# Layer norm, cross attention and capacity-limited top-two mixture of experts

A Trainium2 kernel in raw Bass, and a series of changes to it. Each change is traced through the code, then its result is given.

The kernel walks 4096 tokens in eight groups of 512, two groups per loop trip, with buffers indexed by `u` alternating between the groups. The sync engine issues every DMA, gpsimd normalises the attention input rows and takes the second and third bf16 parts of `qf` and `kf`, and the tensor engine computes projections, scores and weighted sums in PSUM. The scalar engine takes exponentials and copies the query and key projections out, with their first bf16 parts, while the vector engine does row statistics, maxima, quotients and the top-two choice of experts. After the last group the picks are counted per expert, and every engine loads a flag; if an expert is within capacity, a second loop over the eight groups adds the expert outputs to `out`. Counting semaphores order the engines, and `Chain` puts a wait between dependent instructions on one engine.

## The inputs

The reference program's inputs, by name, type and shape:

~~~text
x: float32 [64, 64, 128]
ctx_1024: float32 [64, 64, 128]
L0_xattn_Wq: float32 [128, 128]
L0_xattn_bq: float32 [128]
L0_xattn_Wk: float32 [128, 128]
L0_xattn_bk: float32 [128]
L0_xattn_Wv: float32 [128, 128]
L0_xattn_bv: float32 [128]
L0_xattn_Wo: float32 [128, 128]
L0_xattn_bo: float32 [128]
L0_ffn_gate_w: float32 [8, 128]
L0_ffn_W1: float32 [8, 128, 128]
L0_ffn_b1: float32 [8, 128]
L0_ffn_W2: float32 [8, 128, 128]
L0_ffn_b2: float32 [8, 128]
~~~

## The kernel

This version passes the check below.

~~~python
from contextlib import ExitStack
import concourse.bass as bass
from concourse import mybir
F32 = mybir.dt.float32
BF16 = mybir.dt.bfloat16
I32 = mybir.dt.int32
ALU = mybir.AluOpType
ACT = mybir.ActivationFunctionType
AX = mybir.AxisListType
B, S, D = 64, 64, 128
H, DK = 16, 8
E = 8
TOK = B * S
P = 128
GT = 512
GB = GT // S
G = TOK // GT
NT = GT // P
PAIRS = H // 2
CAP = int(1.25 * TOK / E)
EPS = 1e-5
SCALE = DK ** -0.5
PARTS = 3
PRODUCTS = [(0, 0), (0, 1), (1, 0), (1, 1), (0, 2), (2, 0)]
ROWS = len(PRODUCTS) * 2 * DK
SHIFT_ROWS = 2 * PARTS
DX = D + E
ORDER = [0, 2, 4, 6, 1, 3, 5, 7]
HALF = PAIRS // 2
SPREADS = 16 * len(PRODUCTS)
W_Q, W_K, W_V, W_OT, W_ON = 0, D, 2 * D, 3 * D, 3 * D + DX
W_G = W_ON + D
W_BIAS = W_G + E
W_COLS = W_BIAS + 4
C_IDENT, C_CENTRE, C_ONES = 0, DX, DX + D
C_DESC = C_ONES + 64
C_MASK = C_DESC + NT * E
C_COLS = C_MASK + 2
class Chain:
    def __init__(self, eng, sem, base):
        self.eng, self.sem, self.base, self.n = eng, sem, base, 0
    def link(self, ins):
        ins.then_inc(self.sem, 1)
        self.n += 1
        self.eng.wait_ge(self.sem, self.base + self.n)
def build(nc, x_nat, x_t, ctx_t, weights, consts, shift_ones, ident_b, w1, w2, b1_t, b2_rows, out):
    ctx = ExitStack()
    with ctx:
        def sb(name, shape, dt=F32):
            return ctx.enter_context(nc.sbuf_tensor(name, shape, dt))
        def ps(name):
            return ctx.enter_context(nc.psum_tensor(name, [P, 512], F32))
        def sem(name):
            return ctx.enter_context(nc.semaphore(name))
        wts = sb("wts", [P, W_COLS])
        cst = sb("cst", [P, C_COLS])
        identb = sb("identb", [P, P], BF16)
        onesb = sb("onesb", [P, P], BF16)
        bv_wide = sb("bv_wide", [P, P])
        bo_wide = sb("bo_wide", [P, P])
        bias_row = sb("bias_row", [P, DX])
        xin = [sb(f"xin{i}", [P, NT, D]) for i in range(2)]
        ctxT = [sb(f"ctxT{i}", [P, GT]) for i in range(2)]
        xT = [sb(f"xT{i}", [P, GT]) for i in range(2)]
        stats1 = sb("stats1", [P, NT, 6])
        after_stats = sb("after_stats", [P, 1])
        mv1 = sb("mv1", [P, NT, 2])
        var1 = sb("var1", [P, NT])
        r1 = sb("r1", [P, NT])
        power = sb("power", [P, NT])
        xn = sb("xn", [P, NT, D])
        xnT = sb("xnT", [P, GT])
        qf = sb("qf", [P, GT])
        kf = sb("kf", [P, GT])
        rest_q = sb("rest_q", [P, GT])
        rest_k = sb("rest_k", [P, GT])
        qp = sb("qp", [P, PARTS, GT], BF16)
        kp = sb("kp", [P, PARTS, GT], BF16)
        Qs = [sb(f"Qs{i}", [P, PAIRS, GT], BF16) for i in range(2)]
        Kn = sb("Kn", [ROWS, PAIRS, GT], BF16)
        Ks = [sb(f"Ks{i}", [P, PAIRS, GB, 2, S], BF16) for i in range(2)]
        neg_max = sb("neg_max", [P, NT, H])
        neg_rest = sb("neg_rest", [P, NT, H])
        neg_parts = sb("neg_parts", [P, NT, P], BF16)
        shiftT = sb("shiftT", [H * PARTS, GT], BF16)
        probs = sb("probs", [P, PAIRS, GT])
        Vs = [sb(f"Vs{i}", [P, GB, PAIRS, 32]) for i in range(2)]
        inv_den = sb("inv_den", [P, GT])
        attnT = sb("attnT", [P, GT])
        x1 = [sb(f"x1_{i}", [P, NT, DX]) for i in range(2)]
        stats2 = sb("stats2", [P, NT, 6])
        mv2 = sb("mv2", [P, NT, 2])
        var2 = sb("var2", [P, NT])
        r2 = sb("r2", [P, NT])
        top = sb("top", [P, 4, NT])
        ga = sb("ga", [P, NT, E])
        gb = sb("gb", [P, NT, E])
        first = sb("first", [P, NT, E])
        gc = sb("gc", [P, NT, E])
        logits = sb("logits", [P, G * NT * E])
        picked = sb("picked", [P, G * NT * E], BF16)
        counts = sb("counts", [P, E])
        keep = sb("keep", [P, E])
        any_keep = sb("any_keep", [P, 1])
        any_keep_i = sb("any_keep_i", [P, 1], I32)
        w1s = sb("w1s", [P, E, D])
        w2s = sb("w2s", [P, E, D])
        b1s = sb("b1s", [P, E])
        b2s = sb("b2s", [1, E, D])
        one_row = sb("one_row", [1, P])
        xe = sb("xe", [P, NT, D])
        xe_n = sb("xe_n", [P, NT, D])
        xeT = sb("xeT", [P, GT])
        hidden = [sb(f"hidden{i}", [P, GT]) for i in range(2)]
        comb = sb("comb", [P, NT, E])
        esum = sb("esum", [P, NT])
        st = [ps("st0"), ps("st1")]
        sc = [ps("sc0"), ps("sc1")]
        o_ps = ps("o_ps")
        den_ps = ps("den_ps")
        xb = [ps("xb0"), ps("xb1")]
        w_in = sem("w_in")
        c_in = sem("c_in")
        ones_in = [sem("ones_in0"), sem("ones_in1")]
        x_in = [sem("x_in0"), sem("x_in1")]
        ctx_in = [sem("ctx_in0"), sem("ctx_in1")]
        xt_in = [sem("xt_in0"), sem("xt_in1")]
        q_in = [sem("q_in0"), sem("q_in1")]
        k_in = sem("k_in")
        k_blocks = sem("k_blocks")
        shift_in = sem("shift_in")
        k_out = sem("k_out")
        q_out = sem("q_out")
        stored = [sem("stored0"), sem("stored1")]
        setup_dve = sem("setup_dve")
        setup_pe = sem("setup_pe")
        vs_zero = sem("vs_zero")
        ln1_chain = sem("ln1_chain")
        ln1_done = sem("ln1_done")
        power_set = sem("power_set")
        r1_done = sem("r1_done")
        xn_done = sem("xn_done")
        xnT_mm = sem("xnT_mm")
        xnT_done = sem("xnT_done")
        k_mm = sem("k_mm")
        k_copied = sem("k_copied")
        q_mm = sem("q_mm")
        q_copied = sem("q_copied")
        k_chain = sem("k_chain")
        q_chain = sem("q_chain")
        k_parts = sem("k_parts")
        q_parts = sem("q_parts")
        v_mm = sem("v_mm")
        v_done = sem("v_done")
        s_mm = sem("s_mm")
        max_done = sem("max_done")
        neg_chain = sem("neg_chain")
        neg_zero = sem("neg_zero")
        neg_done = sem("neg_done")
        shift_mm = sem("shift_mm")
        shift_copied = sem("shift_copied")
        st_mm = sem("st_mm")
        exp_done = sem("exp_done")
        half_mm = sem("half_mm")
        norm_chain = sem("norm_chain")
        norm_done = sem("norm_done")
        mix_mm = sem("mix_mm")
        x1_done = sem("x1_done")
        gate_chain = sem("gate_chain")
        gates_done = sem("gates_done")
        count_mm = sem("count_mm")
        count_chain = sem("count_chain")
        keep_known = sem("keep_known")
        ew_in = sem("ew_in")
        xe_in = sem("xe_in")
        e_chain = sem("e_chain")
        var2_done = sem("var2_done")
        r2_done = sem("r2_done")
        xe_done = sem("xe_done")
        xeT_mm = sem("xeT_mm")
        xeT_done = sem("xeT_done")
        hid_mm = sem("hid_mm")
        hid_done = sem("hid_done")
        y_mm = sem("y_mm")
        y_added = sem("y_added")
        e_exp = sem("e_exp")
        e_sub = sem("e_sub")
        e_stored = sem("e_stored")
        ident = cst[:, C_IDENT:C_IDENT + P]
        rhs_x = cst[:, C_IDENT:C_IDENT + DX]
        rhs_attn = wts[:, W_OT:W_OT + DX]
        desc = cst[:, C_DESC:C_DESC + NT * E].rearrange("p (t e) -> p t e", e=E)
        x_dram = x_nat.rearrange("(g t p) d -> g p t d", t=NT, p=P)
        out_dram = out.rearrange("(g t p) d -> g p t d", t=NT, p=P)
        def wide(col):
            return col.unsqueeze(2).to_broadcast([P, NT, E])
        q_scratch, k_scratch = ([nc.dram_tensor(f"{n}_scratch{i}", (P, PARTS, GT), BF16, kind="Internal").ap()
                                 for i in range(2)] for n in "qk")
        q_rows = [s.rearrange("(p r) c n -> r p c n", r=2 * DK) for s in q_scratch]
        k_rows = [s.rearrange("(p r) c n -> r p c n", r=2 * DK) for s in k_scratch]
        block = ctx.enter_context(nc.Block())
        def nr(i, u):
            return i * 2 + u
        @block.sync
        def _(sp):
            def load_inputs(i, u, free=True):
                g = nr(i, u)
                if free:
                    sp.wait_ge(xn_done, g - 1)
                sp.dma_start(xin[u][:], x_dram[g]).then_inc(x_in[u], 16)
                if free:
                    sp.wait_ge(v_mm, g - 1)
                sp.dma_start(ctxT[u][:], ctx_t[g]).then_inc(ctx_in[u], 16)
            def load_xt(i, u, free=True):
                g = nr(i, u)
                if free:
                    sp.wait_ge(mix_mm, 2 * (g - 1))
                sp.dma_start(xT[u][:], x_t[g]).then_inc(xt_in[u], 16)
            def spread(i, u):
                g = nr(i, u)
                sp.wait_ge(k_parts, g + 1)
                sp.dma_start(k_scratch[u], kp[:]).then_inc(k_out, 16)
                sp.wait_ge(q_parts, g + 1)
                sp.dma_start(q_scratch[u], qp[:]).then_inc(q_out, 16)
                sp.wait_ge(k_out, 16 * (g + 1))
                sp.wait_ge(k_blocks, g)
                for t, (_, part) in enumerate(PRODUCTS):
                    row = 2 * t * DK
                    sp.dma_start(Kn[row:row + 2 * DK, :, :], k_rows[u][:, :, part, :]).then_inc(k_in, 16)
                sp.wait_ge(q_out, 16 * (g + 1))
                for t, (part, _) in enumerate(PRODUCTS):
                    row = 2 * t * DK
                    sp.dma_start(Qs[u][row:row + 2 * DK, :, :], q_rows[u][:, :, part, :]).then_inc(q_in[u], 16)
            def shift_rows(i, u):
                g = nr(i, u)
                sp.wait_ge(shift_copied, g + 1)
                for p in range(PAIRS):
                    sp.dma_start(Qs[u][ROWS:ROWS + SHIFT_ROWS, p, :],
                                 shiftT[p * SHIFT_ROWS:(p + 1) * SHIFT_ROWS, :]).then_inc(shift_in, 16)
            def store(i, u):
                g = nr(i, u)
                sp.wait_ge(x1_done, 2 * (g + 1))
                sp.dma_start(out_dram[g], x1[u][:, :, 0:D]).then_inc(stored[u], 16)
            sp.dma_start(ctxT[0][:], ctx_t[0]).then_inc(ctx_in[0], 16)
            sp.dma_start(wts[:], weights).then_inc(w_in, 16)
            sp.dma_start(xin[0][:], x_dram[0]).then_inc(x_in[0], 16)
            sp.dma_start(cst[:], consts).then_inc(c_in, 16)
            sp.dma_start(identb[:], ident_b).then_inc(c_in, 16)
            for u in range(2):
                sp.dma_start(Ks[u][ROWS:ROWS + SHIFT_ROWS, :, :, :, :], shift_ones).then_inc(ones_in[u], 16)
            load_inputs(0, 1, free=False)
            load_xt(0, 0, free=False)
            spread(0, 0)
            shift_rows(0, 0)
            spread(0, 1)
            with sp.Fori(0, G // 2 - 1) as i:
                load_inputs(i + 1, 0)
                sp.wait_ge(mix_mm, 4 * i)
                sp.dma_start(xT[1][:], x_t[nr(i, 1)]).then_inc(xt_in[1], 16)
                shift_rows(i, 1)
                store(i, 0)
                spread(i + 1, 0)
                load_inputs(i + 1, 1)
                load_xt(i + 1, 0)
                shift_rows(i + 1, 0)
                store(i, 1)
                spread(i + 1, 1)
            last = G // 2 - 1
            load_xt(last, 1)
            shift_rows(last, 1)
            store(last, 0)
            store(last, 1)
            for u in range(2):
                sp.wait_ge(stored[u], 16 * (G // 2))
            sp.wait_ge(keep_known, 1)
            go = sp.value_load(any_keep_i[0:1, 0:1], min_val=0, max_val=1)
            with sp.If(go > 0):
                for dst, src in ((w1s[:], w1), (w2s[:], w2), (b1s[:], b1_t), (b2s[:], b2_rows)):
                    sp.dma_start(dst, src).then_inc(ew_in, 16)
                with sp.Fori(0, G) as g:
                    sp.wait_ge(e_stored, 16 * g)
                    sp.dma_start(xe[:], out_dram[g]).then_inc(xe_in, 16)
                    sp.wait_ge(y_added, NT * E * (g + 1))
                    sp.dma_start(out_dram[g], xe[:]).then_inc(e_stored, 16)
                sp.wait_ge(e_stored, 16 * G)
        @block.gpsimd
        def _(pool):
            def normalise(i, u):
                g = nr(i, u)
                pool.wait_ge(ln1_done, g + 1)
                pool.wait_ge(xnT_mm, g)
                inverse_root(var1, r1, r1_done)
                pool.wait_ge(power_set, 1)
                pool.wait_ge(r1_done, g + 1)
                for t in range(NT):
                    last = pool.tensor_scalar(xn[:, t, :], xin[u][:, t, :], mv1[:, t, 0:1], r1[:, t:t + 1],
                                              ALU.subtract, ALU.mult)
                last.then_inc(xn_done, 1)
            def inverse_root(var, r, done):
                pool.tensor_tensor(r[:, :], var[:, :], power[:, :], ALU.pow).then_inc(done, 1)
            def parts(i, u, copied, full, rest, pieces, chain_sem, done):
                g = nr(i, u)
                pool.wait_ge(copied, 2 * (g + 1))
                c = Chain(pool, chain_sem, g)
                pool.tensor_tensor(rest[:, :], full[:, :], pieces[:, 0, :], ALU.subtract)
                c.link(pool.tensor_tensor(pieces[:, 1, :], full[:, :], pieces[:, 0, :], ALU.subtract))
                pool.tensor_tensor(pieces[:, 2, :], rest[:, :], pieces[:, 1, :], ALU.subtract).then_inc(done, 1)
            def parts_k(i, u):
                parts(i, u, k_copied, kf, rest_k, kp, k_chain, k_parts)
            def parts_q(i, u):
                parts(i, u, q_copied, qf, rest_q, qp, q_chain, q_parts)
            pool.memset(power[:, :], -0.5).then_inc(power_set, 1)
            pool.wait_ge(power_set, 1)
            normalise(0, 0)
            parts_k(0, 0)
            parts_q(0, 0)
            for u in range(2):
                pool.memset(Vs[u][:], 0.0).then_inc(vs_zero, 1)
            normalise(0, 1)
            parts_k(0, 1)
            parts_q(0, 1)
            with pool.Fori(0, G // 2 - 1) as i:
                for u in range(2):
                    normalise(i + 1, u)
                    parts_k(i + 1, u)
                    parts_q(i + 1, u)
            pool.wait_ge(keep_known, 1)
            go = pool.value_load(any_keep_i[0:1, 0:1], min_val=0, max_val=1)
            with pool.If(go > 0):
                with pool.Fori(0, G) as g:
                    pool.wait_ge(var2_done, g + 1)
                    inverse_root(var2, r2, r2_done)
        @block.scalar
        def _(act):
            def copy_xnT(i, u):
                act.wait_ge(xnT_mm, nr(i, u) + 1)
                act.activation(xnT[:, :], xb[1][:, :], ACT.Copy).then_inc(xnT_done, 1)
            def copy_k(i, u, free=True):
                g = nr(i, u)
                act.wait_ge(k_mm, g + 1)
                bias = wts[:, W_BIAS + 1:W_BIAS + 2]
                if free:
                    act.wait_ge(k_parts, g)
                act.activation(kf[:, :], xb[0][:, :], ACT.Identity, bias=bias).then_inc(k_copied, 1)
                if free:
                    act.wait_ge(k_out, 16 * g)
                act.activation(kp[:, 0, :], xb[0][:, :], ACT.Identity, bias=bias).then_inc(k_copied, 1)
            def copy_q(i, u, free=True):
                g = nr(i, u)
                act.wait_ge(q_mm, g + 1)
                bias = wts[:, W_BIAS:W_BIAS + 1]
                if free:
                    act.wait_ge(q_parts, g)
                act.activation(qf[:, :], xb[0][:, :], ACT.Identity, bias=bias).then_inc(q_copied, 1)
                if free:
                    act.wait_ge(q_out, 16 * g)
                act.activation(qp[:, 0, :], xb[0][:, :], ACT.Identity, bias=bias).then_inc(q_copied, 1)
            def exps(i, u, s):
                g = nr(i, u)
                if s == 0:
                    act.wait_ge(half_mm, 2 * g)
                act.wait_ge(st_mm, PAIRS * g + s + 1)
                act.activation(probs[:, ORDER[s], :], st[s % 2][:, :], ACT.Exp, scale=SCALE).then_inc(exp_done, 1)
            copy_k(0, 0, free=False)
            copy_xnT(0, 0)
            copy_q(0, 0, free=False)
            copy_k(0, 1)
            copy_xnT(0, 1)
            copy_q(0, 1)
            def step(i, u, ahead=True):
                for s in range(7):
                    exps(i, u, s)
                if ahead:
                    copy_xnT(i + 1, u)
                exps(i, u, 7)
                if ahead:
                    copy_k(i + 1, u)
                    copy_q(i + 1, u)
            with act.Fori(0, G // 2 - 1) as i:
                step(i, 0)
                step(i, 1)
            step(G // 2 - 1, 0, ahead=False)
            step(G // 2 - 1, 1, ahead=False)
            act.wait_ge(keep_known, 1)
            go = act.value_load(any_keep_i[0:1, 0:1], min_val=0, max_val=1)
            with act.If(go > 0):
                act.wait_ge(ew_in, 64)
                with act.Fori(0, G) as g:
                    act.wait_ge(e_sub, g + 1)
                    act.activation(comb[:], ga[:], ACT.Exp).then_inc(e_exp, 1)
                    act.wait_ge(xeT_mm, g + 1)
                    act.activation(xeT[:, :], xb[1][:, :], ACT.Copy).then_inc(xeT_done, 1)
                    for e in range(E):
                        act.wait_ge(hid_mm, E * g + e + 1)
                        act.activation(hidden[e % 2][:, :], xb[0][:, :], ACT.Relu,
                                       bias=b1s[:, e:e + 1]).then_inc(hid_done, 1)
        @block.vector
        def _(dve):
            def row_stats(chain, stats, mv, var, rows):
                for t in range(NT):
                    ins = dve.bn_stats(stats[:, t, :], rows[:, t, 0:D])
                chain.link(ins)
                dve.memset(after_stats[:, :], 0.0)
                for t in range(NT):
                    ins = dve.bn_aggr(mv[:, t, :], stats[:, t, :])
                chain.link(ins)
                return dve.tensor_scalar(var[:, :], mv[:, :, 1], EPS, None, ALU.add)
            def ln1(i, u):
                g = nr(i, u)
                dve.wait_ge(x_in[u], 16 * (i + 1))
                dve.wait_ge(xn_done, g)
                c = Chain(dve, ln1_chain, 2 * g)
                row_stats(c, stats1, mv1, var1, xin[u]).then_inc(ln1_done, 1)
            def copy_v(i, u):
                g = nr(i, u)
                dve.wait_ge(v_mm, g + 1)
                for hh in range(2):
                    rows = slice(hh * S, (hh + 1) * S)
                    src = xb[0][rows, :].rearrange("k (b j q d) -> k (b j) q d", b=GB, q=2, d=DK)
                    for q in range(2):
                        col = q * 2 * DK + hh * DK
                        dst = Vs[u][rows, :, q::2, col:col + DK]
                        last = dve.tensor_copy(dst.rearrange("k b j d -> k b j d"),
                                               src[:, :, q, :].rearrange("k (b j) d -> k b j d", b=GB))
                last.then_inc(v_done, 1)
            def block_k(i, u, free=True):
                g = nr(i, u)
                dve.wait_ge(k_in, SPREADS * (g + 1))
                if free:
                    dve.wait_ge(st_mm, PAIRS * (g - 1))
                for hh in range(2):
                    last = dve.tensor_scalar(Ks[u][0:ROWS, :, :, hh, :],
                                             Kn[:, :, :].rearrange("r p (b k) -> r p b k", k=S),
                                             cst[0:ROWS, C_MASK + hh:C_MASK + hh + 1], None, ALU.mult)
                last.then_inc(k_blocks, 1)
            def row_max(i, u, t):
                dve.wait_ge(s_mm, NT * nr(i, u) + t + 1)
                for n in range(2):
                    last = dve.tensor_reduce(neg_max[:, t, 8 * n:8 * n + 8],
                                             sc[n][:, :].rearrange("q (h k) -> q h k", k=S), AX.X, ALU.max,
                                             negate=True)
                last.then_inc(max_done, 1)
            def neg_part(n):
                return neg_parts[:, :, 0:H * PARTS].rearrange("q t (h r) -> q t h r", r=PARTS)[:, :, :, n]
            def shift_parts(i, u):
                g = nr(i, u)
                dve.wait_ge(max_done, NT * (g + 1))
                c = Chain(dve, neg_chain, 2 * g)
                c.link(dve.tensor_copy(neg_part(0), neg_max[:]))
                dve.tensor_tensor(neg_rest[:], neg_max[:], neg_part(0), ALU.subtract)
                c.link(dve.tensor_tensor(neg_part(1), neg_max[:], neg_part(0), ALU.subtract))
                dve.tensor_tensor(neg_part(2), neg_rest[:], neg_part(1), ALU.subtract).then_inc(neg_done, 1)
            def copy_shift(i, u):
                g = nr(i, u)
                dve.wait_ge(shift_mm, g + 1)
                dve.wait_ge(shift_in, 16 * PAIRS * g)
                dve.tensor_copy(shiftT[:, :], xb[1][0:H * PARTS, 0:GT // 2].bitcast(BF16)).then_inc(shift_copied, 1)
            def quotients(i, u):
                g = nr(i, u)
                dve.wait_ge(half_mm, 2 * (g + 1))
                c = Chain(dve, norm_chain, g)
                c.link(dve.reciprocal(inv_den[:, :], den_ps[:, :]))
                dve.tensor_tensor(attnT[:, :], o_ps[:, :], inv_den[:, :], ALU.mult).then_inc(norm_done, 1)
            def gates(i, u):
                g = nr(i, u)
                dve.wait_ge(stored[u], 16 * i)
                for n in range(2):
                    dve.wait_ge(mix_mm, 2 * g + n + 1)
                    dve.tensor_tensor(x1[u][:, 2 * n:2 * n + 2, :],
                                      sc[n][:, 0:2 * DX].rearrange("p (t d) -> p t d", d=DX),
                                      bias_row[:, :].unsqueeze(1).to_broadcast([P, 2, DX]),
                                      ALU.add).then_inc(x1_done, 1)
                dve.wait_ge(x1_done, 2 * (g + 1))
                c = Chain(dve, gate_chain, 12 * g)
                lo = logits[:, bass.ds(g * (NT * E), NT * E)]
                c.link(dve.tensor_copy(ga[:], x1[u][:, :, D:DX]))
                dve.tensor_copy(lo.rearrange("p (t e) -> p t e", e=E), x1[u][:, :, D:DX])
                pick(c, ga, top[:, 0, :], top[:, 1, :], first)
                c.link(dve.scalar_tensor_tensor(out=gb[:], in0=first[:], scalar=-1e30, in1=ga[:],
                                                op0=ALU.mult, op1=ALU.add))
                pick(c, gb, top[:, 2, :], top[:, 3, :], gc)
                dve.tensor_tensor(picked[:, bass.ds(g * (NT * E), NT * E)], first[:].rearrange("p t e -> p (t e)"),
                                  gc[:].rearrange("p t e -> p (t e)"), ALU.add).then_inc(gates_done, 1)
                assert c.n == 12, c.n
            def pick(c, src, best, lead, chosen):
                c.link(dve.tensor_reduce(best, src[:], AX.X, ALU.max))
                c.link(dve.tensor_tensor(chosen[:], src[:], wide(best), ALU.is_equal))
                c.link(dve.tensor_tensor(chosen[:], chosen[:], desc, ALU.mult))
                c.link(dve.tensor_reduce(lead, chosen[:], AX.X, ALU.max))
                c.link(dve.tensor_tensor(chosen[:], chosen[:], wide(lead), ALU.is_equal))
            dve.wait_ge(w_in, 16)
            ln1(0, 0)
            dve.memset(neg_parts[:], 0.0).then_inc(neg_zero, 1)
            dve.memset(onesb[:], 1.0).then_inc(setup_dve, 1)
            dve.memset(one_row[:], 1.0).then_inc(setup_dve, 1)
            dve.wait_ge(w_in, 16)
            dve.tensor_copy(bv_wide[:], wts[:, W_BIAS + 2:W_BIAS + 3].to_broadcast([P, P])).then_inc(setup_dve, 1)
            dve.tensor_copy(bo_wide[:], wts[:, W_BIAS + 3:W_BIAS + 4].to_broadcast([P, P])).then_inc(setup_dve, 1)
            ln1(0, 1)
            dve.wait_ge(setup_pe, 1)
            dve.tensor_copy(cst[:, C_IDENT + P:C_IDENT + DX], st[0][:, 0:E]).then_inc(setup_dve, 1)
            dve.wait_ge(setup_pe, 2)
            dve.tensor_copy(wts[:, W_OT + D:W_OT + DX], st[1][:, 0:E]).then_inc(setup_dve, 1)
            dve.wait_ge(setup_pe, 3)
            dve.tensor_copy(bias_row[:, :], st[0][:, 0:DX]).then_inc(setup_dve, 1)
            dve.wait_ge(vs_zero, 2)
            copy_v(0, 0)
            dve.wait_ge(c_in, 32)
            block_k(0, 0, free=False)
            for t in range(NT):
                row_max(0, 0, t)
            dve.wait_ge(neg_zero, 1)
            shift_parts(0, 0)
            copy_shift(0, 0)
            def step(i, u, last=False, ahead=True):
                nxt = (i, 1) if u == 0 else (i + 1, 0)
                if not last:
                    copy_v(*nxt)
                if ahead:
                    ln1(i + 1, u)
                if not last:
                    block_k(*nxt)
                    for t in range(NT):
                        row_max(*nxt, t)
                    shift_parts(*nxt)
                    copy_shift(*nxt)
                quotients(i, u)
                gates(i, u)
            with dve.Fori(0, G // 2 - 1) as i:
                step(i, 0)
                step(i, 1)
            step(G // 2 - 1, 0, ahead=False)
            step(G // 2 - 1, 1, last=True, ahead=False)
            dve.wait_ge(count_mm, 1)
            c = Chain(dve, count_chain, 0)
            c.link(dve.tensor_reduce(counts[:, :], st[0][:, 0:G * NT * E].rearrange("p (t e) -> p e t", e=E),
                                     AX.X, ALU.add))
            c.link(dve.tensor_scalar(keep[:, :], counts[:, :], float(CAP), None, ALU.is_le))
            c.link(dve.tensor_reduce(any_keep[:, :], keep[:, :], AX.X, ALU.max))
            dve.tensor_copy(any_keep_i[:, :], any_keep[:, :]).then_inc(keep_known, 1)
            dve.wait_ge(keep_known, 1)
            go = dve.value_load(any_keep_i[0:1, 0:1], min_val=0, max_val=1)
            with dve.If(go > 0):
                with dve.Fori(0, G) as g:
                    mine = bass.ds(g * (NT * E), NT * E)
                    c = Chain(dve, e_chain, 9 * g)
                    dve.wait_ge(xe_in, 16 * (g + 1))
                    row_stats(c, stats2, mv2, var2, xe).then_inc(var2_done, 1)
                    dve.wait_ge(r2_done, g + 1)
                    c.link(dve.tensor_tensor(gb[:], logits[:, mine].rearrange("p (t e) -> p t e", e=E),
                                             wide(r2[:, :]), ALU.mult))
                    c.link(dve.tensor_reduce(top[:, 0, :], gb[:], AX.X, ALU.max))
                    dve.tensor_tensor(ga[:], gb[:], wide(top[:, 0, :]), ALU.subtract).then_inc(e_sub, 1)
                    dve.wait_ge(e_exp, g + 1)
                    c.link(dve.tensor_reduce(esum[:, :], comb[:], AX.X, ALU.add))
                    c.link(dve.reciprocal(esum[:, :], esum[:, :]))
                    c.link(dve.tensor_tensor(comb[:], comb[:], wide(esum[:, :]), ALU.mult))
                    c.link(dve.tensor_tensor(comb[:], comb[:],
                                             picked[:, mine].rearrange("p (t e) -> p t e", e=E), ALU.mult))
                    c.link(dve.tensor_tensor(comb[:], comb[:],
                                             keep[:, :].unsqueeze(1).to_broadcast([P, NT, E]), ALU.mult))
                    assert c.n == 9
                    dve.wait_ge(xeT_mm, g)
                    for t in range(NT):
                        ins = dve.tensor_scalar(xe_n[:, t, :], xe[:, t, :], mv2[:, t, 0:1], r2[:, t:t + 1],
                                                ALU.subtract, ALU.mult)
                    ins.then_inc(xe_done, 1)
                    dve.wait_ge(xe_done, g + 1)
                    for e in range(E):
                        dve.wait_ge(y_mm, E * g + e + 1)
                        if e:
                            dve.wait_ge(y_added, NT * E * g + NT * e)
                        for t in range(NT):
                            dve.scalar_tensor_tensor(out=xe[:, t, :], in0=st[e % 2][:, t * D:(t + 1) * D],
                                                     scalar=comb[:, t, e:e + 1], in1=xe[:, t, :],
                                                     op0=ALU.mult, op1=ALU.add).then_inc(y_added, 1)
        @block.tensor
        def _(pe):
            def k_proj(i, u):
                g = nr(i, u)
                pe.wait_ge(ctx_in[u], 16 * (i + 1))
                pe.matmul(xb[0][:, :], wts[:, W_K:W_K + D], ctxT[u][:, :], start=True, stop=True).then_inc(k_mm, 1)
            def transpose_xn(i, u):
                pe.wait_ge(xn_done, nr(i, u) + 1)
                for t in range(NT):
                    last = pe.transpose(xb[1][:, t * P:(t + 1) * P], xn[:, t, :], ident)
                last.then_inc(xnT_mm, 1)
            def q_proj(i, u):
                g = nr(i, u)
                pe.wait_ge(xnT_done, g + 1)
                pe.wait_ge(k_copied, 2 * (g + 1))
                pe.matmul(xb[0][:, :], wts[:, W_Q:W_Q + D], xnT[:, :], start=True, stop=True).then_inc(q_mm, 1)
            def v_proj(i, u):
                for b in range(GB):
                    for hh in range(2):
                        last = pe.matmul(xb[0][hh * S:(hh + 1) * S, b * 64:(b + 1) * 64],
                                         ctxT[u][:, b * S:(b + 1) * S], wts[:, W_V + hh * 64:W_V + (hh + 1) * 64],
                                         start=True, stop=True)
                last.then_inc(v_mm, 1)
            def scores(i, u, t):
                for b in range(2):
                    for p in range(PAIRS):
                        cols = slice((2 * t + b) * S, (2 * t + b + 1) * S)
                        last = pe.matmul(sc[p // 4][b * S:(b + 1) * S, (p % 4) * P:(p % 4 + 1) * P],
                                         Qs[u][0:ROWS, p, cols], Ks[u][0:ROWS, p, 2 * t + b, :, :], start=True, stop=True)
                last.then_inc(s_mm, 1)
            def transpose_shift(i, u):
                pe.wait_ge(c_in, 32)
                pe.wait_ge(neg_done, nr(i, u) + 1)
                dst = xb[1][:, 0:GT // 2].bitcast(BF16)
                for t in range(NT):
                    last = pe.transpose(dst[:, t * P:(t + 1) * P],
                                        neg_parts[:, t, :], identb[:, :])
                last.then_inc(shift_mm, 1)
            def scores_t(i, u, s):
                g = nr(i, u)
                if s == 0:
                    pe.wait_ge(shift_in, 16 * PAIRS * (g + 1))
                if s >= 2:
                    pe.wait_ge(exp_done, PAIRS * g + s - 1)
                p = ORDER[s]
                for b in range(GB):
                    cols = slice(b * S, (b + 1) * S)
                    last = pe.matmul(st[s % 2][:, cols], Ks[u][0:ROWS + SHIFT_ROWS, p, b, :, :],
                                     Qs[u][0:ROWS + SHIFT_ROWS, p, cols], start=True, stop=True)
                last.then_inc(st_mm, 1)
            def weigh(i, u, half, batches):
                g = nr(i, u)
                if batches[0] == 0:
                    pe.wait_ge(exp_done, PAIRS * g + HALF * (half + 1))
                    if half == 0:
                        pe.wait_ge(norm_done, g)
                        pe.wait_ge(v_done, g + 1)
                for b in batches:
                    for s in range(half * HALF, (half + 1) * HALF):
                        p = ORDER[s]
                        j = p // 2
                        pe.matmul(o_ps[32 * j:32 * j + 32, b * S:(b + 1) * S], Vs[u][:, b, p, :],
                                  probs[:, p, b * S:(b + 1) * S], start=(half == 0 and b == 0),
                                  stop=(half == 1 and b == GB - 1), skip_group_check=True)
            def denominators(i, u, half):
                for s in range(half * HALF, (half + 1) * HALF):
                    p = ORDER[s]
                    j, q = p // 2, p % 2
                    last = pe.matmul(den_ps[32 * j:32 * j + 32, :], cst[:, C_ONES + 32 * q:C_ONES + 32 * q + 32],
                                     probs[:, p, :], start=(half == 0), stop=(half == 1), skip_group_check=True)
                last.then_inc(half_mm, 1)
            def mix(i, u):
                g = nr(i, u)
                pe.wait_ge(norm_done, g + 1)
                pe.wait_ge(xt_in[u], 16 * (i + 1))
                for t in range(NT):
                    dst = sc[t // 2][:, (t % 2) * DX:(t % 2 + 1) * DX]
                    pe.matmul(dst, attnT[:, t * P:(t + 1) * P], rhs_attn, start=True, stop=False)
                    last = pe.matmul(dst, xT[u][:, t * P:(t + 1) * P], rhs_x, start=False, stop=True)
                    if t % 2:
                        last.then_inc(mix_mm, 1)
            pe.wait_ge(w_in, 16)
            k_proj(0, 0)
            pe.wait_ge(c_in, 32)
            pe.matmul(st[0][:, 0:E], cst[:, C_CENTRE:C_CENTRE + P], wts[:, W_G:W_G + E],
                      start=True, stop=True).then_inc(setup_pe, 1)
            transpose_xn(0, 0)
            pe.wait_ge(setup_dve, 5)
            pe.matmul(st[1][:, 0:E], wts[:, W_ON:W_ON + D], cst[:, C_IDENT + P:C_IDENT + DX],
                      start=True, stop=True).then_inc(setup_pe, 1)
            q_proj(0, 0)
            pe.wait_ge(setup_dve, 6)
            pe.matmul(st[0][:, 0:DX], bv_wide[:, :], rhs_attn, start=True, stop=False)
            pe.matmul(st[0][:, 0:DX], bo_wide[:, :], rhs_x, start=False, stop=True).then_inc(setup_pe, 1)
            pe.wait_ge(q_copied, 2)
            v_proj(0, 0)
            pe.wait_ge(v_done, 1)
            k_proj(0, 1)
            transpose_xn(0, 1)
            q_proj(0, 1)
            pe.wait_ge(ones_in[0], 16)
            pe.wait_ge(ones_in[1], 16)
            pe.wait_ge(q_in[0], SPREADS)
            pe.wait_ge(k_blocks, 1)
            for t in range(NT):
                if t:
                    pe.wait_ge(max_done, t)
                scores(0, 0, t)
            transpose_shift(0, 0)
            pe.wait_ge(setup_dve, 7)
            def step(i, u, last=False, ahead=True):
                g = nr(i, u)
                nxt = (i, 1) if u == 0 else (i + 1, 0)
                near, far = range(GB // 2), range(GB // 2, GB)
                scores_t(i, u, 0)
                scores_t(i, u, 1)
                if not last:
                    pe.wait_ge(q_copied, 2 * (g + 2))
                    v_proj(*nxt)
                scores_t(i, u, 2)
                scores_t(i, u, 3)
                weigh(i, u, 0, near)
                scores_t(i, u, 4)
                weigh(i, u, 0, far)
                scores_t(i, u, 5)
                denominators(i, u, 0)
                def next_scores(t):
                    if last:
                        return
                    if t == 0:
                        pe.wait_ge(q_in[nxt[1]], SPREADS * (nxt[0] + 1))
                        pe.wait_ge(k_blocks, g + 2)
                        pe.wait_ge(x1_done, 2 * g)
                    else:
                        pe.wait_ge(max_done, NT * (g + 1) + t)
                    scores(*nxt, t)
                next_scores(0)
                scores_t(i, u, 6)
                next_scores(1)
                if ahead:
                    pe.wait_ge(shift_copied, g + 1)
                    transpose_xn(i + 1, u)
                scores_t(i, u, 7)
                next_scores(2)
                next_scores(3)
                weigh(i, u, 1, near)
                if ahead:
                    pe.wait_ge(v_done, g + 2)
                    k_proj(i + 1, u)
                    pe.wait_ge(xnT_done, g + 3)
                if not last:
                    transpose_shift(*nxt)
                weigh(i, u, 1, far)
                denominators(i, u, 1)
                if ahead:
                    q_proj(i + 1, u)
                if not last:
                    pe.wait_ge(max_done, NT * (g + 2))
                mix(i, u)
            with pe.Fori(0, G // 2 - 1) as i:
                step(i, 0)
                step(i, 1)
            step(G // 2 - 1, 0, ahead=False)
            step(G // 2 - 1, 1, last=True, ahead=False)
            pe.wait_ge(gates_done, G)
            pe.matmul(st[0][:, 0:G * NT * E], onesb[:, :], picked[:, :], start=True, stop=True).then_inc(count_mm, 1)
            pe.wait_ge(keep_known, 1)
            go = pe.value_load(any_keep_i[0:1, 0:1], min_val=0, max_val=1)
            with pe.If(go > 0):
                pe.wait_ge(ew_in, 64)
                with pe.Fori(0, G) as g:
                    pe.wait_ge(xe_done, g + 1)
                    for t in range(NT):
                        ins = pe.transpose(xb[1][:, t * P:(t + 1) * P], xe_n[:, t, :], ident)
                    ins.then_inc(xeT_mm, 1)
                    pe.wait_ge(xeT_done, g + 1)
                    def hid(e):
                        if e:
                            pe.wait_ge(hid_done, E * g + e)
                        pe.matmul(xb[0][:, :], w1s[:, e, :], xeT[:, :], start=True, stop=True).then_inc(hid_mm, 1)
                    hid(0)
                    for e in range(E):
                        pe.wait_ge(hid_done, E * g + e + 1)
                        if e + 1 < E:
                            hid(e + 1)
                        if e >= 2:
                            pe.wait_ge(y_added, NT * E * g + NT * (e - 1))
                        for t in range(NT):
                            dst = st[e % 2][:, t * D:(t + 1) * D]
                            pe.matmul(dst, hidden[e % 2][:, t * P:(t + 1) * P], w2s[:, e, :], start=True, stop=False)
                            ins = pe.matmul(dst, one_row[:, :], b2s[:, e, :], start=False, stop=True)
                        ins.then_inc(y_mm, 1)
def kernel(**inputs):
    import ml_dtypes
    import numpy as np
    import concourse.bacc as bacc
    from concourse.bass_utils import run_bass_kernel_spmd
    a = {k: np.asarray(v) for k, v in inputs.items()}
    x = np.ascontiguousarray(a["x"].reshape(TOK, D))
    ctx = a["ctx_1024"].reshape(TOK, D)
    def by_group(m):
        return np.ascontiguousarray(m.reshape(G, GT, D).transpose(0, 2, 1))
    w = np.zeros((D, W_COLS), np.float32)
    w[:, W_Q:W_Q + D] = a["L0_xattn_Wq"].T
    w[:, W_K:W_K + D] = a["L0_xattn_Wk"].T
    w[:, W_V:W_V + D] = a["L0_xattn_Wv"].reshape(PAIRS, 2, DK, D).transpose(3, 1, 0, 2).reshape(D, D)
    w[:, W_OT:W_OT + D] = a["L0_xattn_Wo"].T
    w[:, W_ON:W_ON + D] = a["L0_xattn_Wo"]
    w[:, W_G:W_G + E] = a["L0_ffn_gate_w"].T
    for n, name in enumerate(("bq", "bk", "bv", "bo")):
        w[:, W_BIAS + n] = a["L0_xattn_" + name]
    c = np.zeros((P, C_COLS), np.float32)
    c[:, C_IDENT:C_IDENT + P] = np.eye(P)
    c[:, C_CENTRE:C_CENTRE + P] = np.eye(P) - 1.0 / D
    for q in range(2):
        for hh in range(2):
            first = C_ONES + 32 * q + 16 * q + 8 * hh
            c[hh * S:(hh + 1) * S, first:first + DK] = 1.0
    c[:, C_DESC:C_DESC + NT * E] = np.tile(np.arange(E, 0, -1), NT)
    for hh in range(2):
        c[:ROWS, C_MASK + hh] = np.arange(ROWS) // DK % 2 == hh
    ones = np.zeros((SHIFT_ROWS, PAIRS, GB, 2, S), ml_dtypes.bfloat16)
    for hh in range(2):
        ones[hh * PARTS:(hh + 1) * PARTS, :, :, hh] = 1.0
    arrays = {
        "x_nat": x, "x_t": by_group(x), "ctx_t": by_group(ctx), "weights": w, "consts": c, "shift_ones": ones,
        "ident_b": np.eye(P).astype(ml_dtypes.bfloat16),
        "w1": np.ascontiguousarray(a["L0_ffn_W1"].transpose(1, 0, 2)),
        "w2": np.ascontiguousarray(a["L0_ffn_W2"].transpose(1, 0, 2)),
        "b1_t": np.ascontiguousarray(a["L0_ffn_b1"].T),
        "b2_rows": np.ascontiguousarray(a["L0_ffn_b2"].reshape(1, E, D)),
    }
    nc = bacc.Bacc("TRN2", target_bir_lowering=False, num_devices=1)
    aps = [nc.dram_tensor(n, v.shape, mybir.dt.from_np(v.dtype), kind="ExternalInput").ap()
           for n, v in arrays.items()]
    out = nc.dram_tensor("out", (TOK, D), F32, kind="ExternalOutput").ap()
    build(nc, *aps, out)
    r = run_bass_kernel_spmd(nc, [arrays], core_ids=[0])
    return r.results[0]["out"].reshape(B, S, D)
~~~

## The check

Each version is built for the chip and then run in the instruction-level simulator with its race detector on. The run must end, and the outputs must be finite and agree with the reference within bounds. A version can fail by a data race (a PSUM bank conflict among them), a semaphore race, a deadlock, NaN or inf, wrong values, a read of memory that it has not written, or a refusal by the build. The simulator fills memory that was never written with NaN and refuses most reads of bytes that still belong to an earlier tile.

## Change 1, to the kernel above

~~~diff
--- before.py
+++ after.py
@@ -131,7 +131,7 @@
         shift_in = sem("shift_in")
         k_out = sem("k_out")
         q_out = sem("q_out")
-        stored = [sem("stored0"), sem("stored1")]
+        x1_free = [sem("x1_free0"), sem("x1_free1")]
         setup_dve = sem("setup_dve")
         setup_pe = sem("setup_pe")
         vs_zero = sem("vs_zero")
@@ -240,7 +240,7 @@
             def store(i, u):
                 g = nr(i, u)
                 sp.wait_ge(x1_done, 2 * (g + 1))
-                sp.dma_start(out_dram[g], x1[u][:, :, 0:D]).then_inc(stored[u], 16)
+                sp.dma_start(out_dram[g], x1[u][:, :, 0:D]).then_inc(x1_free[u], 16)
             sp.dma_start(ctxT[0][:], ctx_t[0]).then_inc(ctx_in[0], 16)
             sp.dma_start(wts[:], weights).then_inc(w_in, 16)
             sp.dma_start(xin[0][:], x_dram[0]).then_inc(x_in[0], 16)
@@ -250,13 +250,12 @@
                 sp.dma_start(Ks[u][ROWS:ROWS + SHIFT_ROWS, :, :, :, :], shift_ones).then_inc(ones_in[u], 16)
             load_inputs(0, 1, free=False)
             load_xt(0, 0, free=False)
+            load_xt(0, 1, free=False)
             spread(0, 0)
             shift_rows(0, 0)
             spread(0, 1)
             with sp.Fori(0, G // 2 - 1) as i:
                 load_inputs(i + 1, 0)
-                sp.wait_ge(mix_mm, 4 * i)
-                sp.dma_start(xT[1][:], x_t[nr(i, 1)]).then_inc(xt_in[1], 16)
                 shift_rows(i, 1)
                 store(i, 0)
                 spread(i + 1, 0)
@@ -265,13 +264,13 @@
                 shift_rows(i + 1, 0)
                 store(i, 1)
                 spread(i + 1, 1)
+                load_xt(i + 1, 1)
             last = G // 2 - 1
-            load_xt(last, 1)
             shift_rows(last, 1)
             store(last, 0)
             store(last, 1)
             for u in range(2):
-                sp.wait_ge(stored[u], 16 * (G // 2))
+                sp.wait_ge(x1_free[u], 16 * (G // 2 + 1))
             sp.wait_ge(keep_known, 1)
             go = sp.value_load(any_keep_i[0:1, 0:1], min_val=0, max_val=1)
             with sp.If(go > 0):
@@ -423,11 +422,9 @@
                         last = dve.tensor_copy(dst.rearrange("k b j d -> k b j d"),
                                                src[:, :, q, :].rearrange("k (b j) d -> k b j d", b=GB))
                 last.then_inc(v_done, 1)
-            def block_k(i, u, free=True):
+            def block_k(i, u):
                 g = nr(i, u)
                 dve.wait_ge(k_in, SPREADS * (g + 1))
-                if free:
-                    dve.wait_ge(st_mm, PAIRS * (g - 1))
                 for hh in range(2):
                     last = dve.tensor_scalar(Ks[u][0:ROWS, :, :, hh, :],
                                              Kn[:, :, :].rearrange("r p (b k) -> r p b k", k=S),
@@ -463,7 +460,7 @@
                 dve.tensor_tensor(attnT[:, :], o_ps[:, :], inv_den[:, :], ALU.mult).then_inc(norm_done, 1)
             def gates(i, u):
                 g = nr(i, u)
-                dve.wait_ge(stored[u], 16 * i)
+                dve.wait_ge(x1_free[u], 16 * (i + 1))
                 for n in range(2):
                     dve.wait_ge(mix_mm, 2 * g + n + 1)
                     dve.tensor_tensor(x1[u][:, 2 * n:2 * n + 2, :],
@@ -491,6 +488,8 @@
             dve.wait_ge(w_in, 16)
             ln1(0, 0)
             dve.memset(neg_parts[:], 0.0).then_inc(neg_zero, 1)
+            for u in range(2):
+                dve.memset(x1[u][:, 0, 0:1], 0.0).then_inc(x1_free[u], 16)
             dve.memset(onesb[:], 1.0).then_inc(setup_dve, 1)
             dve.memset(one_row[:], 1.0).then_inc(setup_dve, 1)
             dve.wait_ge(w_in, 16)
@@ -506,7 +505,7 @@
             dve.wait_ge(vs_zero, 2)
             copy_v(0, 0)
             dve.wait_ge(c_in, 32)
-            block_k(0, 0, free=False)
+            block_k(0, 0)
             for t in range(NT):
                 row_max(0, 0, t)
             dve.wait_ge(neg_zero, 1)
@@ -560,7 +559,6 @@
                     c.link(dve.tensor_tensor(comb[:], comb[:],
                                              keep[:, :].unsqueeze(1).to_broadcast([P, NT, E]), ALU.mult))
                     assert c.n == 9
-                    dve.wait_ge(xeT_mm, g)
                     for t in range(NT):
                         ins = dve.tensor_scalar(xe_n[:, t, :], xe[:, t, :], mv2[:, t, 0:1], r2[:, t:t + 1],
                                                 ALU.subtract, ALU.mult)
@@ -629,7 +627,6 @@
                 if batches[0] == 0:
                     pe.wait_ge(exp_done, PAIRS * g + HALF * (half + 1))
                     if half == 0:
-                        pe.wait_ge(norm_done, g)
                         pe.wait_ge(v_done, g + 1)
                 for b in batches:
                     for s in range(half * HALF, (half + 1) * HALF):
@@ -706,7 +703,6 @@
                     if t == 0:
                         pe.wait_ge(q_in[nxt[1]], SPREADS * (nxt[0] + 1))
                         pe.wait_ge(k_blocks, g + 2)
-                        pe.wait_ge(x1_done, 2 * g)
                     else:
                         pe.wait_ge(max_done, NT * (g + 1) + t)
                     scores(*nxt, t)
~~~

The change replaces `stored` with `x1_free`, primed by a memset of `x1`, moves the `xT[1]` loads, and drops waits in `block_k`, `weigh`, `next_scores` and the expert loop. Two things are to be checked: whether `x1_free[u]` reaches `16 * (i + 1)` only once `x1[u]` may be rewritten, and whether every `scores_t` read of `Ks[u]` ends before `block_k` overwrites it.

Each priming memset adds 16 to its `x1_free[u]`, and each `store` adds 16 through its DMA. Before `gates(i, u)` there are one memset and i stores, 16 * (i + 1) in all, and the next store waits for `x1_done`, which that same `gates` raises. The count is therefore reached only when every earlier store of `x1[u]` has landed. The closing count is 80: one memset and four stores.

For group n of 2 or more, `block_k` sits in the vector step of group n-1. The step before it ran `quotients`, which waited for `half_mm` at 2 * (n - 1). The last of those increments is on `denominators` half 1 of group n-2, issued after its `scores_t` with s = 7. The Trainium skill's TensorE page states that matmuls complete in program order, so those reads of `Ks[u]` are over.

The remaining waits are covered: `mix` waits for `norm_done` before the next `weigh`, `k_blocks` at g + 2 follows the `x1_done` wait in the preceding `gates`, `y_mm` at 8g precedes the rewrite of `xe_n`, and `load_xt(i + 1, 1)` waits for `mix_mm` at 4i + 4.

Verdict: it passes the check.

Result: the version passed the check.

## Change 2, on top of change 1

~~~diff
--- before.py
+++ after.py
@@ -277,11 +277,10 @@
                 for dst, src in ((w1s[:], w1), (w2s[:], w2), (b1s[:], b1_t), (b2s[:], b2_rows)):
                     sp.dma_start(dst, src).then_inc(ew_in, 16)
                 with sp.Fori(0, G) as g:
-                    sp.wait_ge(e_stored, 16 * g)
                     sp.dma_start(xe[:], out_dram[g]).then_inc(xe_in, 16)
                     sp.wait_ge(y_added, NT * E * (g + 1))
                     sp.dma_start(out_dram[g], xe[:]).then_inc(e_stored, 16)
-                sp.wait_ge(e_stored, 16 * G)
+                    sp.wait_ge(e_stored, 16 * (g + 1))
         @block.gpsimd
         def _(pool):
             def normalise(i, u):
@@ -356,8 +355,6 @@
                 act.activation(qp[:, 0, :], xb[0][:, :], ACT.Identity, bias=bias).then_inc(q_copied, 1)
             def exps(i, u, s):
                 g = nr(i, u)
-                if s == 0:
-                    act.wait_ge(half_mm, 2 * g)
                 act.wait_ge(st_mm, PAIRS * g + s + 1)
                 act.activation(probs[:, ORDER[s], :], st[s % 2][:, :], ACT.Exp, scale=SCALE).then_inc(exp_done, 1)
             copy_k(0, 0, free=False)
~~~

The change moves the `e_stored` wait to the end of each expert-loop iteration on the sync engine and removes the `half_mm` wait from `exps`. Two things are to be checked: whether the previous group's `weigh` and `denominators` reads of `probs` end before `exps` overwrites it, and whether each load of `xe` starts only after the preceding store from `xe` has completed.

`exps` for group g and index s writes `probs[:, ORDER[s], :]` after `act.wait_ge(st_mm, PAIRS * g + s + 1)`. That count is raised by the last matmul of `scores_t` for the same g and s. On the tensor queue the step of group g begins with `scores_t(i, u, 0)`, behind the whole step of group g-1, including both halves of `weigh` and both calls of `denominators`. Matmuls start and complete in program order, so `st_mm` at 8g + 1 proves that every read of the previous `probs` has ended. The `half_mm` wait asked for something already implied.

In trip g the sync engine loads `xe`, waits for `y_added` at 32 * (g + 1), stores `xe`, then waits for `e_stored` at 16 * (g + 1). The vector engine adds 8 * 4 = 32 to `y_added` per group, one per update of `xe`, so the store follows all of them. The load of trip g + 1 is issued behind the full 16 of store g. The last trip waits for 128, which covers all eight stores before the block ends.

Verdict: it passes the check.

Result: the version passed the check.

## Change 3, on top of change 2

~~~diff
--- before.py
+++ after.py
@@ -486,7 +486,7 @@
             ln1(0, 0)
             dve.memset(neg_parts[:], 0.0).then_inc(neg_zero, 1)
             for u in range(2):
-                dve.memset(x1[u][:, 0, 0:1], 0.0).then_inc(x1_free[u], 16)
+                dve.memset(after_stats[:, :], 0.0).then_inc(x1_free[u], 16)
             dve.memset(onesb[:], 1.0).then_inc(setup_dve, 1)
             dve.memset(one_row[:], 1.0).then_inc(setup_dve, 1)
             dve.wait_ge(w_in, 16)
~~~

The change makes the two memsets that prime `x1_free` write `after_stats` instead of the first column of each `x1[u]`. Two things are to be checked: whether the successive writes of `after_stats`, including those in `row_stats`, are ordered as the race detector requires, and whether `x1_free[u]` still holds each write of `x1[u]` in `gates` behind the store that last read it.

`ln1(0, 0)` calls `row_stats`, where `dve.memset(after_stats[:, :], 0.0)` stands in front of four `bn_aggr`, and the second `chain.link` waits for the last of them. The first priming memset comes behind that wait. The loop `for u in range(2):` then issues the second memset at once, on the same 128 x 1 elements. The first one raises `x1_free[0]`, but the loop body holds only the memset, so the vector engine waits for nothing between the two. The Trainium skill's VectorE page says that the drain after an instruction is a start-to-start gap and not a visibility fence. These two writes of `after_stats` are unordered.

`x1_free[u]` still receives 16 from its memset and 16 from each store. `gates(i, u)` needs 16 * (i + 1), which takes all i earlier stores, and the next store waits for the `x1_done` that `gates` itself raises. That place holds.

Both memsets write 0.0, so on a chip either order leaves the same bytes. The rule that breaks is the detector's: two writes of the same elements by the vector engine with neither a wait nor an explicit drain between them.

Verdict: it fails with a data race.

Result: the version failed with a data race.

~~~text
RaceCondition: Single-core race (core 0)
WRITE(after_stats) without proper synchronization with prior op WRITE(after_stats) which is DVE instruction #12, but this WRITE is only synchronized with DVE instructions through #9.
Prior Instruction I-659 : DVE Memset out=[dt.float32@after_stats_set:[[1, 128], [1, 1]]] mode=Const constant=0  update:S[x1_free0]+=16
Current Instruction I-660 : DVE Memset out=[dt.float32@after_stats_set:[[1, 128], [1, 1]]] mode=Const constant=0  update:S[x1_free1]+=16
~~~

## Change 4, on top of change 2

~~~diff
--- before.py
+++ after.py
@@ -256,6 +256,8 @@
             spread(0, 1)
             with sp.Fori(0, G // 2 - 1) as i:
                 load_inputs(i + 1, 0)
+                sp.wait_ge(mix_mm, 4 * i)
+                sp.dma_start(xT[1][:], x_t[nr(i, 1)]).then_inc(xt_in[1], 16)
                 shift_rows(i, 1)
                 store(i, 0)
                 spread(i + 1, 0)
@@ -264,8 +266,8 @@
                 shift_rows(i + 1, 0)
                 store(i, 1)
                 spread(i + 1, 1)
-                load_xt(i + 1, 1)
             last = G // 2 - 1
+            load_xt(last, 1)
             shift_rows(last, 1)
             store(last, 0)
             store(last, 1)
@@ -276,11 +278,15 @@
             with sp.If(go > 0):
                 for dst, src in ((w1s[:], w1), (w2s[:], w2), (b1s[:], b1_t), (b2s[:], b2_rows)):
                     sp.dma_start(dst, src).then_inc(ew_in, 16)
-                with sp.Fori(0, G) as g:
-                    sp.dma_start(xe[:], out_dram[g]).then_inc(xe_in, 16)
+                sp.dma_start(xe[:], out_dram[0]).then_inc(xe_in, 16)
+                with sp.Fori(0, G - 1) as g:
                     sp.wait_ge(y_added, NT * E * (g + 1))
                     sp.dma_start(out_dram[g], xe[:]).then_inc(e_stored, 16)
                     sp.wait_ge(e_stored, 16 * (g + 1))
+                    sp.dma_start(xe[:], out_dram[g + 1]).then_inc(xe_in, 16)
+                sp.wait_ge(y_added, NT * E * G)
+                sp.dma_start(out_dram[G - 1], xe[:]).then_inc(e_stored, 16)
+                sp.wait_ge(e_stored, 16 * G)
         @block.gpsimd
         def _(pool):
             def normalise(i, u):
~~~

The change loads `xT[1]` inside the main loop and once after it, keeping the load before the loop, and peels the first load and last store from the expert loop. Two things are to be checked: whether `xt_in[1]` reaches the count `mix` awaits only when that group's `xT[1]` has landed, and whether each `xe` reload follows completion of the store before it.

`xt_in[1]` now receives 16 from `load_xt(0, 1, free=False)`, 16 in each of three trips, and 16 from `load_xt(last, 1)`: 80 for four groups. `mix(i, 1)` waits for 16 * (i + 1), so its count is met one load early.

In trips 0 to 2 another wait covers this. `next_scores(0)` waits for `q_in[0]` from `spread(i + 1, 0)`, issued after the `xT[1]` load. Those copies have 16 rows and use all 16 DMA engines; the Trainium skill's DMA page says that each engine's semaphore increment lands only after that engine's earlier writes. In the final step `next_scores` returns at `if last:`. The remaining wait on a later DMA is `shift_in`, whose copies have six rows and use six engines. The other ten engines' shares of `load_xt(last, 1)` stay unproven. `mix` waits for 64, already supplied by trip 2, and reads `xT[1]` while that load may still be writing.

The `xe` order holds: each reload follows `e_stored` at 16 * (g + 1), seven times, and the last store follows `y_added` at 256. The race is on `xT[1]`.

Verdict: it fails with a data race.

Result: the version failed with a data race.

~~~text
RaceCondition: Single-core race (core 0)
READ(xT1) without proper synchronization with prior op WRITE(xT1) that updates xt_in1 to 80, but this READ only waited on xt_in1 >= 64. The prior op is SDMA packets on HWDGE queue of SP (qSPDynamicHW) engines 0,1,2,3,4,5,6,7,8,9,10,11,12,13,14,15 (#203 on engine 0).
Prior Instruction I-234 :  SP DMACopy wait:S[mix_mm]>=12 out=[dt.float32@xT1_set:[[512, 128], [1, 512]]] in=[dt.float32@x_t_set+458752:[[512, 128], [1, 512]]] queue=qSPDynamicHW mode=Copy oob_is_err=True cce_op=AluOpType.bypass single_packet=False ant_dge_precooked=True  update:S[xt_in1]+=16
[cut]
~~~

## Change 5, to the kernel above

~~~diff
--- before.py
+++ after.py
@@ -277,11 +277,14 @@
             with sp.If(go > 0):
                 for dst, src in ((w1s[:], w1), (w2s[:], w2), (b1s[:], b1_t), (b2s[:], b2_rows)):
                     sp.dma_start(dst, src).then_inc(ew_in, 16)
-                with sp.Fori(0, G) as g:
-                    sp.wait_ge(e_stored, 16 * g)
-                    sp.dma_start(xe[:], out_dram[g]).then_inc(xe_in, 16)
+                sp.dma_start(xe[:], out_dram[0]).then_inc(xe_in, 16)
+                with sp.Fori(0, G - 1) as g:
                     sp.wait_ge(y_added, NT * E * (g + 1))
                     sp.dma_start(out_dram[g], xe[:]).then_inc(e_stored, 16)
+                    sp.wait_ge(e_stored, 16 * (g + 1))
+                    sp.dma_start(xe[:], out_dram[g + 1]).then_inc(xe_in, 16)
+                sp.wait_ge(y_added, NT * E * G)
+                sp.dma_start(out_dram[G - 1], xe[:]).then_inc(e_stored, 16)
                 sp.wait_ge(e_stored, 16 * G)
         @block.gpsimd
         def _(pool):
@@ -357,8 +360,6 @@
                 act.activation(qp[:, 0, :], xb[0][:, :], ACT.Identity, bias=bias).then_inc(q_copied, 1)
             def exps(i, u, s):
                 g = nr(i, u)
-                if s == 0:
-                    act.wait_ge(half_mm, 2 * g)
                 act.wait_ge(st_mm, PAIRS * g + s + 1)
                 act.activation(probs[:, ORDER[s], :], st[s % 2][:, :], ACT.Exp, scale=SCALE).then_inc(exp_done, 1)
             copy_k(0, 0, free=False)
~~~

The change peels the first `xe` load and last store out of the sync engine's expert loop and removes the `half_mm` wait from `exps`. Two things are to be checked: whether the `st_mm` wait in `exps` places each write of `probs` after the previous group's last read of it, and whether `xe_in`, `y_added` and `e_stored` keep every load and store of `xe` in order.

Each step on the tensor queue ends with `weigh(i, u, 1, far)`, `denominators(i, u, 1)` and `mix(i, u)`, and the next step opens with `scores_t(i, u, 0)`. `exps` writes `probs[:, ORDER[s], :]` only after `st_mm` reaches 8g + s + 1, a count raised by the last matmul of that `scores_t`. Since matmuls complete in issue order, the first such count, 8g + 1, comes after the final `denominators` read of group g-1. Every write of `probs` therefore follows all reads of the previous group.

The sync engine loads group 0 into `xe`, then makes G - 1 = 7 trips. Each trip waits for `y_added` at 32 * (g + 1), stores group g, waits for `e_stored` at 16 * (g + 1), and loads group g + 1. The 32 are the 8 * 4 vector updates of `xe` in one group, so a store follows all of them, and a load follows the full completion of the store. After the loop, `y_added` at 256 precedes the eighth store and `e_stored` at 128 closes it. `xe_in` gets 1 + 7 = 8 loads, matching the vector waits of 16 * (g + 1) for eight groups.

Verdict: it passes the check.

Result: the version passed the check.

## Change 6, on top of change 2

~~~diff
--- before.py
+++ after.py
@@ -276,11 +276,15 @@
             with sp.If(go > 0):
                 for dst, src in ((w1s[:], w1), (w2s[:], w2), (b1s[:], b1_t), (b2s[:], b2_rows)):
                     sp.dma_start(dst, src).then_inc(ew_in, 16)
-                with sp.Fori(0, G) as g:
-                    sp.dma_start(xe[:], out_dram[g]).then_inc(xe_in, 16)
+                sp.dma_start(xe[:], out_dram[0]).then_inc(xe_in, 16)
+                with sp.Fori(0, G - 1) as g:
                     sp.wait_ge(y_added, NT * E * (g + 1))
                     sp.dma_start(out_dram[g], xe[:]).then_inc(e_stored, 16)
                     sp.wait_ge(e_stored, 16 * (g + 1))
+                    sp.dma_start(xe[:], out_dram[g + 1]).then_inc(xe_in, 16)
+                sp.wait_ge(y_added, NT * E * G)
+                sp.dma_start(out_dram[G - 1], xe[:]).then_inc(e_stored, 16)
+                sp.wait_ge(e_stored, 16 * G)
         @block.gpsimd
         def _(pool):
             def normalise(i, u):
@@ -486,7 +490,7 @@
             ln1(0, 0)
             dve.memset(neg_parts[:], 0.0).then_inc(neg_zero, 1)
             for u in range(2):
-                dve.memset(x1[u][:, 0, 0:1], 0.0).then_inc(x1_free[u], 16)
+                dve.memset(after_stats[:, :], 0.0).then_inc(x1_free[u], 16)
             dve.memset(onesb[:], 1.0).then_inc(setup_dve, 1)
             dve.memset(one_row[:], 1.0).then_inc(setup_dve, 1)
             dve.wait_ge(w_in, 16)
~~~

The change peels the first `xe` load and last store out of the sync engine's expert loop and points the memsets that prime `x1_free` at `after_stats`. Two things are to be checked: whether `e_stored` and `y_added` order every load and store of `xe` across the peeled loop, and whether all writes of `after_stats` around the priming memsets are ordered as the race detector requires.

The sync engine loads group 0 into `xe`, and each of the G - 1 = 7 trips waits for `y_added` at 32 * (g + 1), stores group g, waits for `e_stored` at 16 * (g + 1) and loads group g + 1. One group makes 8 * 4 = 32 updates of `xe`, so each store follows them, and each reload follows a finished store. The tail waits for 256 updates, stores group 7 and waits for 128. The loads number eight, as the vector engine's `xe_in` waits require, so this place holds.

In `row_stats` the write of `after_stats` lies in front of the `bn_aggr` calls, and `chain.link(ins)` waits for the last of these before the priming code is reached. The priming loop then issues two memsets of `after_stats[:, :]` back to back. The first increments `x1_free[0]`, and nothing in the loop body waits for that increment. Queue order and the pipeline drain on VectorE are not completion fences, so the second write has no ordering behind the first.

Both write 0.0 and a chip would hold the same bytes either way, yet by the detector's rule the two writes race.

Verdict: it fails with a data race.

Result: the version failed with a data race.

~~~text
RaceCondition: Single-core race (core 0)
WRITE(after_stats) without proper synchronization with prior op WRITE(after_stats) which is DVE instruction #12, but this WRITE is only synchronized with DVE instructions through #9.
Prior Instruction I-667 : DVE Memset out=[dt.float32@after_stats_set:[[1, 128], [1, 1]]] mode=Const constant=0  update:S[x1_free0]+=16
Current Instruction I-668 : DVE Memset out=[dt.float32@after_stats_set:[[1, 128], [1, 1]]] mode=Const constant=0  update:S[x1_free1]+=16
~~~
